# A change to a kernel

A Trainium2 kernel in raw Bass. Each change is traced through the code before it is run; then its result is given, and at the end why.

## The inputs

From the reference program:

~~~python
kernel_name = 'mk_audio_tower_d2_tok_audfeat512_r4_7dc85b'
~~~

The reference program's inputs, by name, type and shape:

~~~text
x: float32 [8, 64, 750]
L0_tok_weight: float32 [128, 64, 9]
L0_tok_bias: float32 [128]
L0_attn_Wq: float32 [128, 64]
L0_attn_bq: float32 [64]
L0_attn_Wk: float32 [128, 64]
L0_attn_bk: float32 [64]
L0_attn_Wv: float32 [128, 128]
L0_attn_bv: float32 [128]
L0_attn_gamma: float32 [128]
L0_attn_beta: float32 [128]
L0_ffn_Wr: float32 [128, 8]
L0_ffn_W1: float32 [8, 128, 512]
L0_ffn_b1: float32 [8, 512]
L0_ffn_W2: float32 [8, 512, 128]
L0_ffn_b2: float32 [8, 128]
L1_attn_Wq: float32 [128, 128]
L1_attn_bq: float32 [128]
L1_attn_Wk: float32 [128, 128]
L1_attn_bk: float32 [128]
L1_attn_Wv: float32 [128, 128]
L1_attn_bv: float32 [128]
L1_attn_Wo: float32 [128, 128]
L1_attn_bo: float32 [128]
L1_ffn_Wr: float32 [128, 8]
L1_ffn_br: float32 [8]
L1_ffn_W1: float32 [8, 128, 512]
L1_ffn_b1: float32 [8, 512]
L1_ffn_W2: float32 [8, 512, 128]
L1_ffn_b2: float32 [8, 128]
~~~

## The kernel

This version passes the check below. Parts that the changes do not touch are left out, as marked.

~~~python
from contextlib import ExitStack
import concourse.bass as bass
import concourse.mybir as mybir
import numpy as np
F32, BF16, FP16 = mybir.dt.float32, mybir.dt.bfloat16, mybir.dt.float16
I32 = mybir.dt.int32
ALU = mybir.AluOpType
ACT = mybir.ActivationFunctionType
AX = mybir.AxisListType
class Tensors:
    pass
BATCH, C_IN, SEQ = 8, 64, 750
D = 128
TAPS, PAD = 9, 4
TAP_PAIRS = (TAPS + 1) // 2
TILE = 125
TILES = SEQ // TILE
PAIRS = TILES // 2
HALF = SEQ // 2
TOKENS = BATCH * SEQ
ALL_TILES = BATCH * TILES
# ... lines 22 to 30 left out
MAX_TILES = TOKENS // 128 + EXPERTS
# ... lines 32 to 37 left out
F_TILES = HIDDEN // 128
# ... lines 39 to 44 left out
def constants(nc, ctx):
    T = Tensors()
    T.resid = ctx.enter_context(nc.sbuf_tensor("resid", [TILE, ALL_TILES, D], F32))
    T.ident = ctx.enter_context(nc.sbuf_tensor("ident", [128, 128], F32))
    T.ident16 = ctx.enter_context(nc.sbuf_tensor("ident16", [128, 128], BF16))
    T.minus_half = ctx.enter_context(nc.sbuf_tensor("minus_half", [128, 8], F32))
    T.expert_start = ctx.enter_context(nc.sbuf_tensor("expert_start", [128, 1], I32))
    T.partition = ctx.enter_context(nc.sbuf_tensor("partition", [128, 1], I32))
    T.chunk_of = ctx.enter_context(nc.sbuf_tensor("chunk_of", [128, 1], I32))
    T.start_of = ctx.enter_context(nc.sbuf_tensor("start_of", [128, EXPERTS], F32))
    T.steps = ctx.enter_context(nc.sbuf_tensor("steps", [128, HALF + 1], FP16))
    T.slot_row = ctx.enter_context(nc.sbuf_tensor("slot_row", [128, CAPACITY], F32))
    T.slot_col = ctx.enter_context(nc.sbuf_tensor("slot_col", [128, EXPERTS * SLOT_TILES], F32))
    T.blank = ctx.enter_context(nc.sbuf_tensor("blank", [128, ROW1], F32))
    T.zeros = ctx.enter_context(nc.sbuf_tensor("zeros", [128, 128], F32))
    T.center = ctx.enter_context(nc.sbuf_tensor("center", [128, 128], F32))
    T.tile_table = ctx.enter_context(nc.sbuf_tensor("tile_table", [1, 2, MAX_TILES], I32))
    T.again = ctx.enter_context(nc.sbuf_tensor("rows_taken_again", [128, MAX_TILES], F32))
    T.blanks_stored = ctx.enter_context(nc.semaphore("blanks_stored"))
    T.h3_loaded = [ctx.enter_context(nc.semaphore(f"h3_loaded_{n}")) for n in range(3)]
    return T
def load_residual(sp, T, rows, n, semaphore):
    sp.dma_start(T.resid[:, n * TILES:(n + 1) * TILES, :],
                 rows[n * SEQ:(n + 1) * SEQ, :].rearrange("(p i) d -> p i d", i=TILES)).then_inc(semaphore, 16)
def late_weights(nc, ctx, T):
    def sb(name, shape):
        return ctx.enter_context(nc.sbuf_tensor(name, shape, F32))
    T.wq_sb, T.wk_sb, T.wv_sb = sb("d_w_q", [D, D]), sb("d_w_k", [D, D]), sb("d_w_v", [D, D + EXPERTS])
    T.bq_sb, T.bk_sb = sb("d_b_q", [D, 1]), sb("d_b_k", [D, 1])
    T.bv_sb, T.bo_sb = sb("d_b_v", [TILE, D]), sb("d_b_o", [TILE, D])
    T.wo_sb = sb("d_w_o", [D, D + EXPERTS])
    T.wr_sb = sb("d_w_r", [D, EXPERTS])
    T.br_sb = sb("d_b_r", [TILE, EXPERTS])
    T.w1_sb = sb("experts_w1", [D, EXPERTS, ROW_W1])
    T.w2_sb = sb("experts_w2", [128, EXPERTS * F_TILES * D])
    T.b2_sb = sb("e_b2", [128, EXPERTS * D])
    T.weights_loaded = ctx.enter_context(nc.semaphore("late_weights_loaded"))
    T.LOADS = 13
# ... lines 83 to 95 left out
def prepare(nc, T):
    with ExitStack() as ctx:
        filled = ctx.enter_context(nc.semaphore("filled"))
        made = ctx.enter_context(nc.semaphore("identities_made"))
        block = ctx.enter_context(nc.Block())
        @block.gpsimd
        def _(pool):
# ... lines 103 to 106 left out
            for m in (T.ident, T.ident16):
# ... lines 108 to 114 left out
        def _(dve):
            dve.wait_ge(made, 4)
            dve.tensor_scalar(T.center[:], T.ident[:], -1.0 / D, None, ALU.add)
# ... lines 118 to 121 left out
def conv_and_causal_attention(nc, T, x, conv_w, conv_b, wq, bq, wk, bk, wv, bv, gamma, beta, wr,
                              h2_rows, x2_rows, logits_rows, a1, f1, moe_rows):
    with ExitStack() as ctx:
        def sb(name, shape, dt=F32):
            return ctx.enter_context(nc.sbuf_tensor(name, shape, dt))
        def sem(name):
            return ctx.enter_context(nc.semaphore(name))
        CONV_LOADS, LOADS = 3, 9
        xpad = sb("xpad", [128, SEQ + 2 * PAD])
# ... lines 131 to 133 left out
        w_v = sb("w_v", [D, D])
        b_qk = sb("b_qk", [2 * D_ATT, 1])
        b_v = sb("b_v", [TILE, D])
        gam = sb("gam", [TILE, D])
# ... lines 138 to 145 stand in the diff
        v = sb("v", [TILE, 2, TILES, D])
        probs = sb("probs", [TILE, 2, TILES, TILE])
        probsT = sb("probsT", [TILE, TILES, TILE])
        neg_max = sb("neg_max", [TILE, TILES])
        row_sum = sb("row_sum", [TILE, TILES])
        row_inv = sb("row_inv", [TILE, TILES])
        y = sb("y", [TILE, 2 * TILES, D])
        z = sb("z", [TILE, TILES, D])
        hb = sb("hb", [TILE, TILES, D])
        x2 = sb("x2", [TILE, TILES, D])
        x2T = sb("x2T", [D, SEQ])
# ... lines 157 to 160 left out
        rs1 = sb("rs1", [TILE, TILES])
        nm1 = sb("nm1", [TILE, TILES])
        shift1 = sb("shift1", [TILE, TILES])
        st2 = sb("st2", [TILE, TILES, 6])
        mv2 = sb("mv2", [TILE, TILES, 2])
        ve2 = sb("ve2", [TILE, TILES])
        rs2 = sb("rs2", [TILE, TILES])
        st3 = sb("st3", [TILE, TILES, 6])
        mv3 = sb("mv3", [TILE, TILES, 2])
        ve3 = sb("ve3", [TILE, TILES])
        rs3 = sb("rs3", [TILE, TILES])
        ps = ctx.enter_context(nc.psum_tensor("ps", [128, 8, 512], F32))
# ... lines 173 to 179 stand in the diff
        conv_loaded, weights_loaded = sem("conv_loaded"), sem("weights_loaded")
        pads_zero = sem("pads_zero")
        mask_made = sem("mask_made")
        x_loaded = sem("x_loaded")
        make_done, make_read = sem("make_done"), sem("make_read")
        close_done, close_read = sem("close_done"), sem("close_read")
# ... lines 186 to 192 stand in the diff
        probs_ready = sem("probs_ready")
        probsT_done = sem("probsT_done")
        probsT_ready = sem("probsT_ready")
        pv_done = sem("pv_done")
        y_ready = sem("y_ready")
        ve2_done, rs2_done = sem("ve2_done"), sem("rs2_done")
        hb_ready = sem("hb_ready")
        h2_ready = sem("h2_ready")
        ve3_done, rs3_done = sem("ve3_done"), sem("rs3_done")
        x2_ready = sem("x2_ready")
        h2_stored, x2_stored, logits_stored = sem("h2_stored"), sem("x2_stored"), sem("logits_stored")
        block = ctx.enter_context(nc.Block())
        def wait(eng, semaphore, value):
# ... lines 206 to 212 stand in the diff
            sp.dma_start(xpad[0:C_IN, PAD:PAD + SEQ], src).then_inc(x_loaded, 16)
            sp.dma_start(xpad[C_IN:128, PAD - 1:PAD - 1 + SEQ], src).then_inc(x_loaded, 16)
        @block.sync
        def _(sp):
# ... lines 217 to 222 left out
            for dst, src in ((w_qk[:, 0:D_ATT], wq), (w_qk[:, D_ATT:], wk), (w_v[:], wv),
# ... lines 224 to 226 left out
                             (bet[:], beta.partition_broadcast(TILE))):
                sp.dma_start(dst, src).then_inc(weights_loaded, 16)
            sp.wait_ge(mask_made, 1)
            with nc.allow_non_contiguous_dma(reason="8 columns of 128"):
                sp.dma_start(w_r[:, 0:EXPERTS], wr).then_inc(weights_loaded, 16)
            def step(b, has_make, has_attend, has_close):
                if has_make:
                    if not (isinstance(b, int) and b == BATCH - 2):
                        src = x_rows(b + 2)
                        sp.wait_ge(make_done, MAKES * (b + 1) + PAIRS)
                        load_x(sp, src)
                if has_close:
                    c = b - 1
                    row, tile = sp.snap(SEQ * c), sp.snap(TILES * c)
                    sp.wait_ge(x2_ready, PAIRS * (c + 1))
                    sp.dma_start(tile_layout(x2_rows[bass.ds(row, SEQ), :]), x2[:]).then_inc(x2_stored, 16)
                    sp.dma_start(tile_layout(h2_rows[bass.ds(row, SEQ), :]),
                                 T.resid[:, bass.ds(tile, TILES), :]).then_inc(h2_stored, 16)
            step(-1, True, False, False)
            step(0, True, True, False)
            load_late_weights(nc, sp, T, a1, f1)
            store_blanks(sp, T, moe_rows)
            step(1, True, True, True)
            with sp.Fori(2, BATCH - 2) as b:
                step(b, True, True, True)
            step(BATCH - 2, True, True, True)
            step(BATCH - 1, False, True, True)
            step(BATCH, False, False, True)
            sp.wait_ge(x2_stored, 16 * BATCH)
            sp.wait_ge(h2_stored, 16 * BATCH)
            sp.wait_ge(logits_stored, 16 * BATCH)
        @block.tensor
        def _(pe):
            def make(b, n):
# ... lines 261 to 267 stand in the diff
                    for i in (2 * n, 2 * n + 1):
                        for m in range(TAP_PAIRS):
                            at = TILE * i + 2 * m
                            mm = pe.matmul(bank[0:TILE, D * (i % 2):D * (i % 2) + D], xpad[:, at:at + TILE],
                                           w_conv[:, m, :], start=(m == 0), stop=(m == TAP_PAIRS - 1))
                elif n < 6:
# ... lines 274 to 280 stand in the diff
                mm.then_inc(make_done, 1)
            def close(b, n):
                wait(pe, close_read, CLOSES * b + min(n, 3))
                if n < 3:
                    pe.wait_ge(x2_ready, PAIRS * b + n + 1)
                    for i in (2 * n, 2 * n + 1):
                        mm = pe.transpose(ps_close[:, 128 * (i % 2):128 * (i % 2) + TILE], x2[:, i, :], T.ident[0:TILE, 0:TILE])
                else:
                    h = n - 3
                    mm = pe.matmul((ps_close, ps_make)[h][:, 0:HALF], w_r[:], x2T[:, h * HALF:(h + 1) * HALF], start=True, stop=True)
# ... lines 291 to 305 stand in the diff
                    if lo >= hi:
                        continue
                    pe.matmul(bank[0:TILE, lo:hi, 0:TILE], qT[:, i * TILE:(i + 1) * TILE],
                              kT[:, lo * TILE:hi * TILE], start=True, stop=(hi <= i))
                pe.matmul(bank[0:TILE, i, 0:TILE], T.ident16[0:TILE, 0:TILE], causal[0:TILE, :],
                          start=False, stop=True).then_inc(scores_done, 1)
            def turn_probs(b, i):
                n = TILES * b + i
                if i == 0:
                    pe.wait_ge(v_ready, b + 1)
                pe.wait_ge(probs_ready, n + 1)
                wait(pe, probsT_ready, n)
                for j in range(min(4, i + 1)):
                    mm = pe.transpose(ps_probsT[:, j, 0:TILE], probs[:, i % 2, j, :], T.ident[0:TILE, 0:TILE])
                if i == 4:
                    wait(pe, close_read, CLOSES * (b - 1))
                    if not (isinstance(b, int) and b == BATCH - 1):
                        pe.wait_ge(make_read, MAKES * (b + 1) + PAIRS)
                for j in range(4, i + 1):
                    mm = pe.transpose(ps_probsT_last[:, j - 4, 0:TILE], probs[:, i % 2, j, :], T.ident[0:TILE, 0:TILE])
# ... lines 326 to 337 stand in the diff
            def step(b, has_make, has_attend, has_close):
                for i in range(TILES):
                    if has_attend and i < TILES - 1:
# ... lines 341 to 348 stand in the diff
                        make(b + 1, 3)
                    if has_attend:
# ... lines 351 to 363 stand in the diff
                if has_close:
                    close(b - 1, 3)
                    close(b - 1, 4)
            pe.wait_ge(conv_loaded, 16 * CONV_LOADS)
            pe.wait_ge(mask_made, 6)
            step(-1, True, False, False)
            step(0, True, True, False)
            step(1, True, True, True)
            with pe.Fori(2, BATCH - 1) as b:
                step(b, True, True, True)
            step(BATCH - 1, False, True, True)
            step(BATCH, False, False, True)
        @block.scalar
        def _(act):
            def move_pair(done, count, to, bank, g, read):
                act.wait_ge(done, count)
                act.copy(to[:, 2 * g * TILE:(2 * g + 2) * TILE].rearrange("p (s t) -> p s t", s=2),
                         bank[:, 0:256].rearrange("p (s t) -> p s t", s=2)[:, :, 0:TILE]).then_inc(read, 1)
            def exp(b, i):
                act.wait_ge(max_done, TILES * b + i + 1)
                act.activation(probs[:, i % 2, 0:i + 1, :], ps_scores[i % 2][0:TILE, 0:i + 1, 0:TILE], ACT.Exp,
                               bias=neg_max[:, i:i + 1], accum_out=row_sum[:, i:i + 1]).then_inc(probs_ready, 1)
            def norm(b, to, rs, shift, rs_done, ready):
# ... lines 387 to 393 stand in the diff
            def step(b, has_make, has_attend, has_close):
                for i in range(TILES):
                    if has_make and i == 5:
                        move_pair(make_done, MAKES * (b + 1) + 4, xnT, ps_make, 0, make_read)
                    if has_attend:
                        act.wait_ge(probsT_done, TILES * b + i + 1)
                        m = min(4, i + 1)
                        copy = act.copy(probsT[:, 0:m, :], ps_probsT[:, 0:m, 0:TILE])
                        if i >= 4:
                            copy = act.copy(probsT[:, 4:i + 1, :], ps_probsT_last[:, 0:i - 3, 0:TILE])
                        copy.then_inc(probsT_ready, 1)
# ... lines 405 to 424 stand in the diff
                    wait(act, logits_stored, 16 * (b - 1))
                    for h in range(2):
                        act.wait_ge(close_done, CLOSES * (b - 1) + 4 + h)
                        act.copy(logits[:, h, :], (ps_close, ps_make)[h][0:8, 0:HALF]).then_inc(close_read, 1)
                    act.wait_ge(close_read, CLOSES * b)
                    act.dma_start(logits_rows[:, bass.ds(SEQ * (b - 1), SEQ)],
                                  logits[:].rearrange("e a t -> e (a t)")).then_inc(logits_stored, 16)
            act.wait_ge(weights_loaded, 16 * LOADS)
            step(-1, True, False, False)
            step(0, True, True, False)
            step(1, True, True, True)
            with act.Fori(2, BATCH - 1) as b:
                step(b, True, True, True)
            step(BATCH - 1, False, True, True)
            step(BATCH, False, False, True)
        @block.gpsimd
        def _(pool):
            pool.memset(xpad[:], 0.0).then_inc(pads_zero, 1)
# ... lines 443 to 454 left out
            def rsqrt(var_done, count, rs, ve, done, nm=None, shift=None):
                pool.wait_ge(var_done, count)
                last = pool.tensor_tensor(rs[:], ve[:], T.minus_half[0:TILE, 0:TILES], ALU.pow)
                if nm is not None:
                    pool.drain()
# ... lines 460 to 479 stand in the diff
            step(1, True, True, True)
            with pool.Fori(2, BATCH - 1) as b:
                step(b, True, True, True)
            step(BATCH - 1, False, True, True)
            step(BATCH, False, False, True)
        @block.vector
        def _(dve):
            def resid_tile(n):
                return T.resid[:, bass.ds(n, 1), :].rearrange("p a d -> p (a d)")
            def stats(src_of, tiles, st):
                dve.drain()
                for t in tiles:
                    dve.bn_stats(st[:, t, :], src_of(t))
            def collect(st, mv, ve, ve_done, nm=None):
                dve.drain()
                for t in range(TILES):
                    dve.bn_aggr(mv[:, t, :], st[:, t, :])
                dve.drain()
                if nm is not None:
                    dve.tensor_scalar(nm[:], mv[:, :, 0], -1.0, None, ALU.mult)
                dve.tensor_scalar(ve[:], mv[:, :, 1], LN_EPS, None, ALU.add).then_inc(ve_done, 1)
            def take_conv(b, i):
                if 1 <= i <= 3:
                    g = i - 1
                    dve.wait_ge(make_done, MAKES * b + g + 1)
                    dve.tensor_tensor(T.resid[:, bass.ds(TILES * b + 2 * g, 2), :],
                                      (ps_close if g == 1 else ps_make)[0:TILE, 0:2 * D].rearrange("p (s d) -> p s d", d=D),
                                      b_conv[:, :].unsqueeze(1).to_broadcast([TILE, 2, D]), ALU.add).then_inc(make_read, 1)
                    stats(lambda t: resid_tile(TILES * b + t), (2 * g, 2 * g + 1), st1)
            def project(b):
                dve.wait_ge(v_done, b + 1)
                wait(dve, pv_done, TILES * (b - 1))
                dve.tensor_tensor(v[:, bass.ds(b % 2, 1), :, :].rearrange("p a (s i) d -> p (a s) i d", s=2),
                                  ps_v.rearrange("p s (i d) -> p s i d", d=D),
                                  b_v[:, :].unsqueeze(1).unsqueeze(1).to_broadcast([TILE, 2, 3, D]), ALU.add).then_inc(v_ready, 1)
# ... lines 515 to 518 left out
            def y_tile(b, i):
                return y[:, bass.ds(b % 2 * TILES + i, 1), :].rearrange("p a d -> p (a d)")
            def finish(b, i):
                n = TILES * b + i
                dve.wait_ge(probs_ready, n + 1)
                dve.reciprocal(row_inv[:, i:i + 1], row_sum[:, i:i + 1])
                if i == 0:
                    dve.drain()
# ... lines 527 to 541 stand in the diff
                    dve.drain()
                    dve.wait_ge(rs2_done, b + 1)
                    dve.wait_ge(hb_ready, b + 1)
                    for t in range(TILES):
                        dve.scalar_tensor_tensor(resid_tile(TILES * b + t), z[:, t, :], rs2[:, t:t + 1], hb[:, t, :],
                                                 ALU.mult, ALU.add).then_inc(h2_ready, 1)
                if i == 2:
                    stats(lambda t: resid_tile(TILES * b + t), range(TILES), st3)
                if i == 4:
                    collect(st3, mv3, ve3, ve3_done)
                if i == 5:
                    dve.wait_ge(rs3_done, b + 1)
                    wait(dve, x2_stored, 16 * b)
                    wait(dve, close_done, CLOSES * (b - 1) + 3)
                    for t in range(TILES):
                        norm = dve.tensor_scalar(x2[:, t, :], resid_tile(TILES * b + t), mv3[:, t, 0:1], rs3[:, t:t + 1],
                                                 ALU.subtract, ALU.mult)
                        if t % 2:
                            norm.then_inc(x2_ready, 1)
            def step(b, has_make, has_attend, has_close):
                for i in range(TILES):
                    if has_attend and i < TILES - 1:
# ... lines 564 to 577 stand in the diff
                    project(b + 1)
                    negmax(b + 1, 0)
            dve.wait_ge(conv_loaded, 16 * CONV_LOADS)
            step(-1, True, False, False)
            step(0, True, True, False)
            step(1, True, True, True)
            with dve.Fori(2, BATCH - 1) as b:
                step(b, True, True, True)
            step(BATCH - 1, False, True, True)
            step(BATCH, False, False, True)
def select_tokens(nc, T, logits_rows, x2_rows):
    with ExitStack() as ctx:
        def sb(name, shape, dt=F32):
            return ctx.enter_context(nc.sbuf_tensor(name, shape, dt))
        def sem(name):
            return ctx.enter_context(nc.semaphore(name))
# ... lines 594 to 604 left out
        before = sb("chunks_before", [128, EXPERTS, CHUNKS])
# ... lines 606 to 629 left out
        ps = ctx.enter_context(nc.psum_tensor("p_ps", [128, 8, 512], F32))
# ... lines 631 to 650 left out
        def _(pool):
# ... lines 652 to 667 left out
            pool.affine_select(out=step_back[:], in_=T.ident[:], compare_op=ALU.not_equal, fill=-1.0, base=1,
# ... lines 669 to 675 left out
        def _(pe):
            pe.wait_ge(d, 1)
            pe.transpose(ps[0:1, 0, 0:128], own_max[:], T.ident[:]).then_inc(pe_s, 1)
# ... lines 679 to 685 left out
            for k in range(3):
                mm = pe.transpose(ps[0:TILE, 3, 128 * k:128 * k + 128], p[:, k * TILE:(k + 1) * TILE], T.ident[:])
            mm.then_inc(pe_s, 1)
            with pe.Fori(0, SEARCHES // TURN) as it:
# ... lines 690 to 707 left out
        def _(dve):
# ... lines 709 to 713 left out
            dve.tensor_copy(max_spread[:], max_row[:, :].unsqueeze(2).to_broadcast([1, EXPERTS, CHUNKS])).then_inc(d, 1)
# ... lines 715 to 729 left out
            with dve.Fori(0, SEARCHES // TURN) as it:
                for j in range(TURN):
# ... lines 732 to 744 left out
                    dve.scalar_tensor_tensor(trials[:], steps[:], digit_bits[:, 0:1], found[:, :].to_broadcast([128, 3]),
# ... lines 746 to 775 left out
def experts_by_token_choice(nc, T, x2_rows, h2_rows, w1, b1, w2, b2):
    GROUP = 4
    GROUPS = EXPERTS * CAPACITY // (GROUP * 128)
    RING = 4
    LOOK_AHEAD = 3
    PER_EXPERT = GROUPS // EXPERTS
    with ExitStack() as ctx:
        def sb(name, shape, dt=F32):
            return ctx.enter_context(nc.sbuf_tensor(name, shape, dt))
        def sem(name):
            return ctx.enter_context(nc.semaphore(name))
# ... lines 787 to 800 left out
        ps = ctx.enter_context(nc.psum_tensor("c_ps", [128, 8, 512], F32))
# ... lines 802 to 814 left out
        def wait(eng, semaphore, value):
            if not isinstance(value, int) or value > 0:
                eng.wait_ge(semaphore, value)
# ... lines 818 to 830 left out
        def _(pool):
            def gather(G):
                r = G % RING
                wait(pool, y_scaled, G - RING + 1)
                for i in range(GROUP):
                    pool.wait_ge(ids_ready, GROUP * G + i + 1)
                    pool.indirect_dma_start(
                        out=xs[:, r, i, :], out_offset=None, in_=x2_rows[:, :],
                        in_offset=bass.IndirectOffsetOnAxis(ap=ids[:, r, i:i + 1], axis=0)).then_inc(gathered[r], 16)
            def scatter(G):
# ... lines 841 to 844 left out
                for i in range(GROUP):
                    pool.indirect_dma_start(
                        out=h2_rows[:, :], out_offset=bass.IndirectOffsetOnAxis(ap=ids_out[:, G % RING, i:i + 1], axis=0),
# ... lines 848 to 857 left out
        def _(pe):
# ... lines 859 to 867 left out
            def turn_x(G):
                pe.wait_ge(gathered[G % RING], 64 * (G // RING + 1))
                wait(pe, xT_ready, G)
                for i in range(GROUP):
                    mm = pe.transpose(ps_x[:, 128 * i:128 * i + 128], xs[:, G % RING, i, 0:D], T.ident[:])
                mm.then_inc(xT_done, 1)
# ... lines 874 to 881 left out
            def output(G):
                pe.wait_ge(h_ready, F_TILES * (G + 1))
                wait(pe, y_read, G - 1)
                for i in range(GROUP):
                    for f in range(F_TILES):
                        mm = pe.matmul(ps_y[:, G % 2, 128 * i:128 * i + 128], hT[:, G % 2, f, 128 * i:128 * i + 128],
                                       w2_sb[G // PER_EXPERT % 2][:, f, :], start=(f == 0), stop=(f == F_TILES - 1))
                mm.then_inc(y_done, 1)
# ... lines 890 to 917 left out
        def _(dve):
# ... lines 919 to 934 left out
            def scale(G):
# ... lines 936 to 938 left out
                dve.tensor_tensor(ysum[:], ps_y[:, G % 2, :].rearrange("p (i d) -> p i d", d=D),
                                  b2_sb[e % 2][:, :].unsqueeze(1).to_broadcast([128, GROUP, D]), ALU.add).then_inc(y_read, 1)
# ... lines 941 to 943 left out
                dve.tensor_tensor(ys[:, r], ysum[:], xs[:, r, :, D + e:D + e + 1].to_broadcast([128, GROUP, D]),
# ... lines 945 to 952 left out
def sigmoid_attention(nc, ctx, T, ps, h3_rows, split_q, split_k, moe_rows):
    def sb(name, shape, dt=F32):
        return ctx.enter_context(nc.sbuf_tensor(name, shape, dt))
    def sem(name):
        return ctx.enter_context(nc.semaphore(name))
    STEPS = 2 * STEPS_OF_GROUP
    GROUP_HEADS = HEADS // 2
# ... lines 960 to 962 left out
    MAKES = ("T0", "T1", "Q0", "Q1", "K0", "K1")
# ... lines 964 to 970 left out
    WIDE = D + EXPERTS
    H = PAIRS
    xn = sb("d_xn", [TILE, TILES, D])
    xnT = sb("d_xnT", [D, SEQ])
    rest = sb("d_rest", [D, 2, SEQ])
    parts = sb("d_parts", [D, 2, PARTS, SEQ], BF16)
    qs = sb("d_qs", [HEAD_D * SLOTS, HEADS, SEQ], BF16)
    ks = sb("d_ks", [HEAD_D * SLOTS, HEADS, SEQ], BF16)
# ... lines 979 to 981 left out
    ao = sb("d_ao", [128, SEQ])
    hb = sb("d_hb", [TILE, TILES, D])
# ... lines 984 to 990 left out
    st1, st2 = sb("d_st1", [TILE, TILES, 6]), sb("d_st2", [TILE, TILES, 6])
    mv1, mv2 = sb("d_mv1", [TILE, TILES, 2]), sb("d_mv2", [TILE, TILES, 2])
    ve1, ve2 = sb("d_ve1", [TILE, TILES]), sb("d_ve2", [TILE, TILES])
    rs1, rs2 = sb("d_rs1", [TILE, TILES]), sb("d_rs2", [TILE, TILES])
    logits = sb("d_logits", [TILE, H, EXPERTS])
    best = sb("d_best", [TILE, H])
    first = sb("d_first", [TILE, H, EXPERTS])
# ... lines 998 to 1011 left out
    spare, back, passed, before = table("spare"), table("back"), table("passed"), table("before")
# ... lines 1013 to 1021 left out
    ve1_done, rs1_done = sem("d_ve1_done"), sem("d_rs1_done")
    ve2_done, rs2_done = sem("d_ve2_done"), sem("d_rs2_done")
    xn_ready = sem("d_xn_ready")
# ... lines 1025 to 1030 left out
    v_ready = sem("d_v_ready")
    scores_done, weights_ready = sem("d_scores_done"), sem("d_weights_ready")
    av_done, ao_ready = sem("d_av_done"), sem("d_ao_ready")
    hb_ready, h4_ready = sem("d_hb_ready"), sem("d_h4_ready")
# ... lines 1035 to 1040 left out
    def wait(eng, semaphore, value):
        if not isinstance(value, int) or value > 0:
            eng.wait_ge(semaphore, value)
    def shown(b):
        return b + 1 < BATCH, b + 2 < BATCH, b >= 1
    def side_products():
        numbers = {}
        names = [(0, name) for name in FIRST]
        for b in range(BATCH - 1):
            names += [(b + 1, name) for name in MAKES]
# ... lines 1051 to 1069 left out
    def load_stack(eng, b, which, g):
# ... lines 1071 to 1073 left out
        to, stored, firsts = ((qs, split_q, (0, 0, 0)), (ks, split_k, (0, 1, 2)))[which]
        stored_rows = stored.rearrange("s (r h) t -> (s r) h t", h=HEADS)
        R = HEAD_D
        for at, n, first_part in zip((0, 3, 5), (3, 2, 1), firsts):
            eng.dma_start(to[R * at:R * (at + n), heads, :], stored_rows[R * first_part:R * (first_part + n), heads, :])\
# ... lines 1079 to 1094 left out
    def tensor(pe):
        def by_blocks(out, lhsT, rhs, columns, **flags):
            for c in range(0, columns, 32):
                end = min(c + 32, columns)
                mm = pe.matmul(out[c:end], lhsT[:, c:end], rhs, tile_position=(0, c), **flags)
            return mm
# ... lines 1101 to 1103 left out
        def turn(b, n):
            bank = begin(b, f"T{n}")
            pe.wait_ge(xn_ready, 2 * b + n + 1)
            for i in range(H):
                mm = pe.transpose(bank[:, 128 * i:128 * i + TILE], xn[:, H * n + i, :], T.ident[0:TILE, 0:TILE])
            mm.then_inc(side_done, 1)
        def project(b, name, lo, hi):
            bank = begin(b, name)
            w, h = {"Q": T.wq_sb, "K": T.wk_sb}[name[0]], int(name[1])
            mm = by_blocks(bank[:, lo:hi], w[:], xnT[:, h * HALF + lo:h * HALF + hi], D, start=True, stop=True)
            if hi == HALF:
                mm.then_inc(side_done, 1)
        def value_tile(b, n, i):
            bank = begin(b, f"V{n}")
            at = TILE * (H * n + i)
            mm = by_blocks(bank[0:TILE, WIDE * i:WIDE * i + WIDE], xnT[:, at:at + TILE], T.wv_sb[:], TILE,
                           start=True, stop=True)
            if i == H - 1:
                mm.then_inc(side_done, 1)
        def output_tile(b, half, i):
            bank = begin(b, f"W{half}")
            pe.wait_ge(ao_ready, 2 * b + half + 1)
            at = HALF * half + TILE * i
            mm = by_blocks(bank[0:TILE, WIDE * i:WIDE * i + WIDE], ao[:, at:at + TILE], T.wo_sb[:], TILE,
                           start=True, stop=True)
            if i == H - 1:
                mm.then_inc(side_done, 1)
        def counts(b, half):
            bank = begin(b, f"C{half}")
            pe.wait_ge(chosen_ready, 2 * b + half + 1)
            which = chosen[:].rearrange("p i e -> p (i e)")
            pe.matmul(bank[0:TILE, 0:H * EXPERTS], earlier[:], which, start=True, stop=True)
            pe.matmul(bank[:, 64:64 + H * EXPERTS], ones[:], which, start=True, stop=True).then_inc(side_done, 1)
        def beside(b, s):
            has_make, _, has_close = shown(b)
            for name, piece in (PIECES_AT[s] if has_make else LAST_PIECES_AT.get(s, ())):
# ... lines 1140 to 1146 left out
                if kind == "C" and has_close:
                    counts(b - 1, n)
                if name == "W1" and has_close:
                    output_tile(b - 1, 1, piece)
                if name == "W0" and (s > 0 or has_close):
                    output_tile(b if s > 0 else b - 1, 0, piece)
        def scores(b, s, u):
# ... lines 1154 to 1157 left out
            for j in range(2):
                head = GROUP_HEADS * g + 2 * u + j
                mm = by_blocks(ps_scores[u][:, j, :], ks[:, head, i * TILE:(i + 1) * TILE],
                               qs[:, head, half * HALF:(half + 1) * HALF], TILE, start=True, stop=True)
            mm.then_inc(scores_done, 1)
        def values(b, s, u):
            g, half, i = s // STEPS_OF_GROUP, s % STEPS_OF_GROUP // TILES, s % TILES
            begins = g == 0 and i == 0
            if u == 0:
                if s % STEPS_OF_GROUP == 0:
                    pe.wait_ge(v_ready, 2 * b + g + 1)
                if begins:
                    wait(pe, ao_ready, 2 * b + half - 1)
                pe.wait_ge(weights_ready, 2 * (STEPS * b + s) + 2)
            columns = (slice(0, CUT), slice(CUT, HALF))[u]
            if begins:
                if u == 1:
                    return
                columns = slice(0, HALF)
            for j in range(GROUP_HEADS):
                mm = pe.matmul(ps_ao[half][32 * j:32 * j + 32, columns], v_wide[:, i, GROUP_HEADS * g + j, :],
                               weights[:, s % WEIGHT_RING, j, columns], start=begins,
                               stop=(g == 1 and i == TILES - 1 and u == 1), tile_position=(0, 32 * j))
            if u == 1 or begins:
                mm.then_inc(av_done, 1)
# ... lines 1183 to 1195 left out
        pe.transpose(ps[:, 1, 0:D], T.wo_sb[:, 0:D], T.ident[:]).then_inc(route_done, 1)
        pe.transpose(ps[:, 2, 0:TILE], T.bo_sb[:], T.ident[0:TILE, 0:TILE]).then_inc(route_done, 1)
# ... lines 1198 to 1224 left out
        for n in range(2):
            mm = pe.matmul(ps[0:1, 0, 64 * n:64 * n + MAX_TILES], of_tile[:, n:n + 1], T.ident[0:MAX_TILES, 0:MAX_TILES],
                           start=True, stop=True)
        mm.then_inc(table_turned, 1)
        pe.wait_ge(back_ready, 1)
        pe.matmul(ps[:, 3, 0:MAX_TILES], ones_f[:], back_of[:], start=True, stop=True).then_inc(table_turned, 1)
    def scalar(act):
# ... lines 1232 to 1246 left out
        for n, (to, src) in enumerate(((wo_turned[:], ps[:, 1, 0:D]), (bo_turned[:], ps[:, 2, 0:TILE]),
# ... lines 1248 to 1250 left out
            act.copy(to, src).then_inc(route_read, 1)
# ... lines 1252 to 1262 left out
    def gpsimd(pool):
# ... lines 1264 to 1274 left out
        def add_bias(b, half):
            wait(pool, h4_ready, 2 * (b - 1) + half + 1)
            pool.tensor_tensor(half_of(hb, half), T.resid[:, bass.ds(TILES * b + H * half, H), :],
                               T.bo_sb[:, :].unsqueeze(1).to_broadcast([TILE, H, D]), ALU.add).then_inc(hb_ready, 1)
        def close_rsqrt(b, half):
            pool.wait_ge(ve2_done, 2 * b + half + 1)
            pool.tensor_tensor(half_of(rs2, half), half_of(ve2, half), T.minus_half[0:TILE, 0:H], ALU.pow).then_inc(rs2_done, 1)
            pool.wait_ge(rs2_done, 2 * b + half + 1)
            if (b, half) != (BATCH - 1, 1):
                for t in range(H * half, H * half + H):
                    norm = pool.tensor_scalar(rows[:, t, 0:D], rows[:, t, D:2 * D], mv2[:, t, 0:1], rs2[:, t:t + 1],
                                              ALU.subtract, ALU.mult)
                norm.then_inc(rows_ready, 1)
        def prepare_rsqrt(b):
            pool.wait_ge(ve1_done, b + 1)
            pool.tensor_tensor(rs1[:], ve1[:], T.minus_half[0:TILE, 0:TILES], ALU.pow).then_inc(rs1_done, 1)
            pool.wait_ge(rs1_done, b + 1)
            pool.tensor_tensor(std[:, b % 2, :], ve1[:], rs1[:], ALU.mult).then_inc(std_ready, 1)
        def prepare_norm(b):
            pool.wait_ge(side_done, side[b - 1, "T1"] + 1)
            for t in range(TILES):
                norm = pool.tensor_scalar(xn[:, t, :], T.resid[:, TILES * b + t, :], mv1[:, t, 0:1], rs1[:, t:t + 1],
# ... lines 1297 to 1308 left out
        def step(b):
            has_make, has_prepare, has_close = shown(b)
# ... lines 1311 to 1342 left out
    def vector(dve):
# ... lines 1344 to 1365 left out
        def take_projected(b, name):
            bank = made(b, name)
# ... lines 1368 to 1609 left out
def experts_by_router(nc, ctx, T, ps, attention, moe_rows, w1_sb, w2_sb, b2_sb, out_rows):
    RING = 6
    TURNS = MAX_TILES // RING
    assert TURNS * RING == MAX_TILES
    def sb(name, shape, dt=F32):
        return ctx.enter_context(nc.sbuf_tensor(name, shape, dt))
    def sem(name):
        return ctx.enter_context(nc.semaphore(name))
# ... lines 1618 to 1636 left out
    def wait(eng, semaphore, value):
        if not isinstance(value, int) or value > 0:
            eng.wait_ge(semaphore, value)
# ... lines 1640 to 1751 left out
        def finish(it, r):
            j = RING * it + r
            dve.wait_ge(base_ready, j + 1)
            dve.wait_ge(y_done, j + 1)
            dve.tensor_tensor(out[r][:], ps_y[r % 2], base[r % 2][:], ALU.add).then_inc(out_ready, 1)
# ... lines 1757 to 1767 left out
def second_layer(nc, T, h3_rows, split_q, split_k, moe_rows, out_rows):
    with ExitStack() as ctx:
        ps = ctx.enter_context(nc.psum_tensor("d_ps", [128, 8, 512], F32))
# ... lines 1771 to 1803 left out
        T = constants(nc, ctx)
# ... lines 1805 to 1843 left out
~~~

## The check

Each version is built for the chip and then run in the instruction-level simulator with its race detector on. The run must end, and the outputs must be finite and agree with the reference within bounds. A version can fail by a data race, a semaphore race, a deadlock, NaN or inf, wrong values, a read of memory that it has not written, or a refusal by the build. The simulator fills memory that was never written with NaN and refuses most reads of bytes that still belong to an earlier tile.

## Change 1, to the kernel above

~~~diff
--- before.py
+++ after.py
@@ -138,8 +138,7 @@
         bet = sb("bet", [TILE, D])
         w_r = sb("w_r", [D, 128])
         causal = sb("causal", [128, TILE], BF16)
-        xn = sb("xn", [TILE, TILES, D])
-        xn_kept = sb("xn_kept", [TILE, 2, TILES, D])
+        xn = sb("xn", [TILE, 2, TILES, D])
         xnT = sb("xnT", [D, SEQ])
         qT = sb("qT", [128, SEQ])
         kT = sb("kT", [128, SEQ])
@@ -173,7 +172,7 @@
         ps_scores = [ps[:, 2 * n:2 * n + 2, :].rearrange("p a (s d) -> p (a s) d", d=128) for n in range(2)]
         ps_probsT = ps[0:TILE, 4, :].rearrange("p (s d) -> p s d", d=128)
         ps_probsT_last = ps[0:TILE, 7, 0:256].rearrange("p (s d) -> p s d", d=128)
-        ps_out = ps[0:TILE, 5, 0:D]
+        ps_out = [ps[0:TILE, 1 if i == 4 else 5, 0:D] for i in range(TILES)]
         ps_v = ps[0:TILE, 4:6, 0:3 * D]
         ps_make, ps_close = ps[:, 6, :], ps[:, 7, :]
         MAKES, CLOSES = 8, 5
@@ -186,7 +185,6 @@
         ve1_done = sem("ve1_done")
         rs1_done = sem("rs1_done")
         xn_ready = sem("xn_ready")
-        xn_kept_ready = sem("xn_kept_ready")
         v_done, v_ready = sem("v_done"), sem("v_ready")
         scores_done = sem("scores_done")
         max_done = sem("max_done")
@@ -206,7 +204,9 @@
             if not isinstance(value, int) or value > 0:
                 eng.wait_ge(semaphore, value)
         def make_bank(n):
-            return {1: ps_close, 5: ps[:, 3, :], 7: ps[:, 2, :]}.get(n, ps_make)
+            return {1: ps_close, 4: ps[:, 0, :], 5: ps[:, 3, :], 7: ps[:, 2, :]}.get(n, ps_make)
+        def xn_tile(b, i):
+            return xn[:, bass.ds(b % 2, 1), i, :].rearrange("p a d -> p (a d)")
         def x_rows(b):
             return x[bass.ds(b, 1)].rearrange("a c t -> (a c) t")
         def load_x(sp, src):
@@ -261,7 +261,7 @@
                 bank = make_bank(n)
                 if n < 2:
                     wait(pe, close_read, CLOSES * (b - 2))
-                wait(pe, make_read, MAKES * b + (0, 0, 1, 3, 4, 4, 6, 6)[n])
+                wait(pe, make_read, MAKES * b + (0, 0, 1, 3, 3, 3, 6, 6)[n])
                 if n < 3:
                     if n == 0:
                         pe.wait_ge(x_loaded, 32 * (b + 1))
@@ -274,7 +274,7 @@
                     g = n - 3
                     pe.wait_ge(xn_ready, PAIRS * b + g + 1)
                     for i in (2 * g, 2 * g + 1):
-                        mm = pe.transpose(bank[:, 128 * (i % 2):128 * (i % 2) + TILE], xn[:, i, :], T.ident[0:TILE, 0:TILE])
+                        mm = pe.transpose(bank[:, 128 * (i % 2):128 * (i % 2) + TILE], xn_tile(b, i), T.ident[0:TILE, 0:TILE])
                 else:
                     h = n - 6
                     mm = pe.matmul(bank[:, 0:HALF], w_qk[:], xnT[:, h * HALF:(h + 1) * HALF], start=True, stop=True)
@@ -291,15 +291,15 @@
                 mm.then_inc(close_done, 1)
             def project_v(b):
                 wait(pe, probsT_ready, TILES * b)
-                wait(pe, y_ready, TILES * b - 1)
+                wait(pe, y_ready, TILES * b)
                 for i in range(TILES):
                     mm = pe.matmul(ps_v[:, i // 3, D * (i % 3):D * (i % 3) + D], xnT[:, i * TILE:(i + 1) * TILE], w_v[:],
                                    start=True, stop=True)
                 mm.then_inc(v_done, 1)
             def scores(b, i):
                 n = TILES * b + i
-                if i == 0:
-                    pe.wait_ge(make_read, MAKES * (b + 1))
+                if i in (0, 3):
+                    pe.wait_ge(make_read, MAKES * b + (MAKES - 1 if i == 0 else MAKES))
                 wait(pe, probs_ready, n - 1)
                 bank = ps_scores[i % 2]
                 for lo, hi in ((0, min(4, i + 1)), (4, i + 1)):
@@ -326,12 +326,11 @@
                 mm.then_inc(probsT_done, 1)
             def values(b, i):
                 n = TILES * b + i
-                if i == TILES - 1 and not (isinstance(b, int) and b == BATCH - 1):
-                    pe.wait_ge(v_ready, b + 2)
                 pe.wait_ge(probsT_ready, n + 1)
-                wait(pe, y_ready, n)
+                if i != 4:
+                    wait(pe, y_ready, n - (i == 5))
                 for j in range(i + 1):
-                    mm = pe.matmul(ps_out, probsT[:, j, :],
+                    mm = pe.matmul(ps_out[i], probsT[:, j, :],
                                    v[:, bass.ds(b % 2, 1), j, :].rearrange("p a d -> p (a d)"),
                                    start=(j == 0), stop=(j == i))
                 mm.then_inc(pv_done, 1)
@@ -341,8 +340,6 @@
                         scores(b, i + 1)
                     if i > 0 and has_attend:
                         values(b, i - 1)
-                    if i == 0 and has_close:
-                        values(b - 1, TILES - 1)
                     if has_make and i < 3:
                         make(b + 1, i)
                     if has_make and i == 5:
@@ -351,13 +348,16 @@
                         turn_probs(b, i)
                 if not has_attend and has_make:
                     pe.wait_ge(weights_loaded, 16 * LOADS)
-                if has_attend and has_close:
-                    pe.wait_ge(probsT_ready, TILES * (b + 1))
-                for n in (4, 5, 6, 7):
-                    if has_make:
-                        make(b + 1, n)
-                    if has_close and n < 7:
-                        close(b - 1, n - 4)
+                if has_make:
+                    make(b + 1, 4)
+                    make(b + 1, 5)
+                if has_attend:
+                    values(b, TILES - 1)
+                for n in range(3):
+                    if has_close:
+                        close(b - 1, n)
+                    if has_make and n < 2:
+                        make(b + 1, 6 + n)
                 if has_make:
                     project_v(b + 1)
                     scores(b + 1, 0)
@@ -387,7 +387,7 @@
                 act.wait_ge(rs_done, b + 1)
                 first = act.snap(TILES * b)
                 for t in range(TILES):
-                    step = act.activation(to[:, t, :], T.resid[:, bass.ds(first + t, 1), :].rearrange("p a d -> p (a d)"),
+                    step = act.activation(to(t), T.resid[:, bass.ds(first + t, 1), :].rearrange("p a d -> p (a d)"),
                                           ACT.Identity, bias=shift[:, t:t + 1], scale=rs[:, t:t + 1])
                     if t % 2:
                         step.then_inc(ready, 1)
@@ -405,20 +405,20 @@
                     if has_attend and i < TILES - 1:
                         exp(b, i + 1)
                     if has_make and i == 4:
-                        wait(act, xn_kept_ready, b + 1)
-                        wait(act, make_done, MAKES * b + 6)
-                        norm(b + 1, xn, rs1, shift1, rs1_done, xn_ready)
-                for n in (4, 5, 6, 7):
-                    if has_make and n < 6:
+                        wait(act, y_ready, TILES * b)
+                        norm(b + 1, lambda t: xn_tile(b + 1, t), rs1, shift1, rs1_done, xn_ready)
+                for n in (4, 5):
+                    if has_make:
                         move_pair(make_done, MAKES * (b + 1) + n + 1, xnT, make_bank(n), n - 3, make_read)
-                    if has_make and n >= 6:
+                for n in (6, 7, 8):
+                    if has_close:
+                        move_pair(close_done, CLOSES * (b - 1) + n - 5, x2T, ps_close, n - 6, close_read)
+                    if has_make and n < 8:
                         columns = slice((n - 6) * HALF, (n - 5) * HALF)
                         act.wait_ge(make_done, MAKES * (b + 1) + n + 1)
                         act.activation(qT[0:D_ATT, columns], make_bank(n)[0:D_ATT, 0:HALF], ACT.Identity, bias=b_qk[0:D_ATT, 0:1])
                         act.activation(kT[0:D_ATT, columns], make_bank(n)[D_ATT:, 0:HALF], ACT.Identity, bias=b_qk[D_ATT:, 0:1])\
                             .then_inc(make_read, 1)
-                    if has_close and n < 7:
-                        move_pair(close_done, CLOSES * (b - 1) + n - 3, x2T, ps_close, n - 4, close_read)
                 if has_make:
                     exp(b + 1, 0)
                 if has_close:
@@ -460,20 +460,16 @@
                     last = pool.tensor_tensor(shift[:], nm[:], rs[:], ALU.mult)
                 last.then_inc(done, 1)
             def step(b, has_make, has_attend, has_close):
-                if has_close:
-                    c = b - 1
-                    wait(pool, h2_ready, TILES * c)
-                    pool.tensor_tensor(hb[:], T.resid[:, bass.ds(TILES * c, TILES), :],
-                                       bet[:, :].unsqueeze(1).to_broadcast([TILE, TILES, D]), ALU.add).then_inc(hb_ready, 1)
-                    rsqrt(ve2_done, b, rs2, ve2, rs2_done)
                 if has_make:
                     rsqrt(ve1_done, b + 2, rs1, ve1, rs1_done, nm1, shift1)
                 if has_close:
                     rsqrt(ve3_done, b, rs3, ve3, rs3_done)
-                if has_make:
-                    pool.wait_ge(xn_ready, PAIRS * (b + 2))
-                    pool.tensor_copy(xn_kept[:, bass.ds((b + 1) % 2, 1), :, :].rearrange("p a i d -> p (a i) d"), xn[:])\
-                        .then_inc(xn_kept_ready, 1)
+                if has_attend:
+                    wait(pool, x2_ready, PAIRS * b)
+                    wait(pool, h2_ready, TILES * b)
+                    pool.tensor_tensor(hb[:], T.resid[:, bass.ds(TILES * b, TILES), :],
+                                       bet[:, :].unsqueeze(1).to_broadcast([TILE, TILES, D]), ALU.add).then_inc(hb_ready, 1)
+                    rsqrt(ve2_done, b + 1, rs2, ve2, rs2_done)
             step(-1, True, False, False)
             pool.wait_ge(weights_loaded, 16 * LOADS)
             step(0, True, True, False)
@@ -527,15 +523,12 @@
                 else:
                     stats(lambda t: y_tile(b, t), (i - 1,), st2)
                 if i == 0:
-                    dve.wait_ge(xn_kept_ready, b + 1)
+                    dve.wait_ge(xn_ready, PAIRS * (b + 1))
                 dve.wait_ge(pv_done, n + 1)
-                dve.scalar_tensor_tensor(y_tile(b, i), ps_out, row_inv[:, i:i + 1],
-                                         xn_kept[:, bass.ds(b % 2, 1), i, :].rearrange("p a d -> p (a d)"),
+                dve.scalar_tensor_tensor(y_tile(b, i), ps_out[i], row_inv[:, i:i + 1], xn_tile(b, i),
                                          ALU.mult, ALU.add).then_inc(y_ready, 1)
             def close(b, i):
                 if i == 0:
-                    stats(lambda t: y_tile(b, t), (TILES - 1,), st2)
-                    collect(st2, mv2, ve2, ve2_done)
                     for t in range(TILES):
                         dve.scalar_tensor_tensor(z[:, t, :], y_tile(b, t), mv2[:, t, 0:1], gam[:], ALU.subtract, ALU.mult)
                 if i == 1:
@@ -564,14 +557,16 @@
                         negmax(b, i + 1)
                     if has_attend and i > 0:
                         finish(b, i - 1)
-                    if has_close and i == 0:
-                        finish(b - 1, TILES - 1)
                     if has_make:
                         take_conv(b + 1, i)
                     if has_close:
                         close(b - 1, i)
                     if has_make and i == 3:
                         collect(st1, mv1, ve1, ve1_done, nm1)
+                if has_attend:
+                    finish(b, TILES - 1)
+                    stats(lambda t: y_tile(b, t), (TILES - 1,), st2)
+                    collect(st2, mv2, ve2, ve2_done)
                 if has_make:
                     if not has_attend:
                         dve.wait_ge(weights_loaded, 16 * LOADS)
~~~

### Trace

1. Hunks in order.
- `xn` becomes `[TILE, 2, TILES, D]` and `xn_kept` goes.
- `ps_out` becomes a list: bank 1 for i=4, else bank 5.
- `xn_kept_ready` goes.
- `make_bank(4)` becomes bank 0; `xn_tile` is new.
- `make_read` offsets become `(0,0,1,3,3,3,6,6)`.
- The transpose reads `xn_tile(b, i)`.
- `project_v` waits `y_ready` for `TILES * b`.
- `scores` waits `make_read` for 8b+7 at i=0 and for 8b+8 at i=3.
- `values` loses its `v_ready` wait, and its `y_ready` wait changes.
- PE `step`: `values(b, 5)` moves to the end of its own step, and the make/close order changes.
- ACT: `to(t)`, `norm` waits on `y_ready`, and the move order changes.
- Pool: the `hb` add and the second rsqrt move to the step of b; the xn copy goes.
- DVE: `finish(b, 5)`, its stats and `collect` move to the end of step b.

2. Space and operands. `xn_kept` went and `xn` doubled, so SBUF use falls by one [TILE, TILES, D] buffer. The new outputs `ps[0:TILE, 1, 0:D]` and `ps[:, 0, :]` each lie in one bank and are written by TensorE. `xn_tile` slices with `bass.ds(b % 2, 1)`, the form already used for `v`. Nothing here gives ground for a refusal.

3. Does ACT overwrite an `xn` slot that is still being read? `norm(b+1, ...)` writes slot (b+1)%2, last read by `finish(b-1, *)`. `wait(act, y_ready, TILES * b)` counts all six of those reads. The PE transposes of that slot belong to batch b-1, and their results were moved by ACT itself after `make_done`. The reader `finish(b, 0)` waits `xn_ready` for `PAIRS * (b + 1)`. This closes.

4. Does `make(b+1, 4)` in bank 0, or `make(b+1, 5)` in bank 3, hit scores still in use? `turn_probs(b, 5)` runs before both on PE and waits `probs_ready` for 6b+6, so exp(b,4) and exp(b,5) have read their banks. Those exps wait on `max_done`, so negmax is past as well. Safe.

5. Is `values(b, 4)` in bank 1 safe without the `y_ready` wait? Column tile 4 of `ps_scores[0]` lies in bank 1. `turn_probs(b, 4)` had waited `probs_ready` for 6b+5, so exp(b,4) is finished. The following writer of bank 1 is `scores(b+1, 4)`, issued after `project_v(b+1)`, which waits `y_ready` for 6(b+1), so `finish(b, 4)` has read. `values(b, 5)` returns to bank 5 with `y_ready` at least 6b+4, so `finish(b, 3)` has read bank 5.

6. The removed PE wait `probsT_ready, TILES * (b+1)` guarded bank 7 against `close`. `values(b, 5)` now precedes `close(b-1, 0)` and waits `probsT_ready` for 6b+6, the same count.

7. What replaces the full `make_read` wait in `scores`? Before, `scores(b, 0)` waited for 8(b+1), meaning the results of all eight makes read. Now it waits for 8b+7, and the eighth read is awaited only by `scores(b, 3)`. Data first: `qT`/`kT` columns 0..374 come from make 6, and tiles 0, 1 and 2 end at column 375, so they need only that half. The operands are covered.

8. The bank of make 7 is another matter. `make_bank(7)` is `ps[:, 2, :]`, and `ps_scores[1]` is banks 2 and 3. `scores(b, 1)` writes bank 2, tiles 0 and 1 (two 125-column pieces). Which line makes it wait until ACT has read make 7 out of bank 2?

Trip b=0, by hand on PE:
- step(-1): `make(0, 4)`, `make(0, 5)`, `make(0, 6)` after `make_read` reaches 6, then `make(0, 7)`, also after 6, into bank 2 columns 0..374.
- `project_v(0)`: its `probsT_ready` and `y_ready` values are 0, so it has no wait.
- `scores(0, 0)`: waits `make_read` for 7, the read of make 6, and writes bank 0.
- step(0), i=0: `scores(0, 1)`. `i in (0, 3)` is false. `wait(pe, probs_ready, n - 1)` has n=1, value 0, so nothing is emitted. It writes bank 2 at once.

On ACT, the n=6 pass increments `make_read` to 7, and only then does the n=7 pass wait `make_done` for 8 and run two activations reading `make_bank(7)[0:D_ATT, 0:HALF]` and `[D_ATT:, 0:HALF]`. The eighth increment follows the second. So 7 permits `scores(0, 1)` while both reads of bank 2 are still to come; the bytes overlap. `start=True` there overwrites the unread Q/K projection.

9. Could an indirect line close it? `close(b-1, 3)` waits `close_read` for 5(b-1)+3, raised by ACT's move in the n=8 pass, issued after the make 7 activations. It stands before the next step's `scores(b+1, 1)`, and ScalarE is a strict FIFO, so from step(1) on there is cover. In step(-1) and step(0) `has_close` is False and no close is issued. Thus `scores(0, 1)` has no cover. `scores(1, 1)` waits `probs_ready` for 6, which is exp(0,5); ACT issues that before make 7 of batch 1 is read, so it too is uncovered. PE's own order says nothing about ACT's reads.

10. The Trainium skill's PSUM page says the hardware does not arbitrate between two engines on one bank and quadrant, and that semaphores must guard it. That is the situation in bank 2.

11. Remaining: deadlock. `hb` of step b waits `x2_ready` 3b and `h2_ready` 6b, both raised by DVE within step b's close, which needs `hb_ready` b and `rs2_done` b from Pool's preceding step. DVE's `finish(b, 5)` needs `values(b, 5)`, which PE issues before the closes. PE's `close(b-1, 0)` needs `x2_ready`, raised at DVE i=5. No cycle appears. `make_read` counts 0..2 come from DVE, and ACT's follow through `make(3)`'s wait for 3, so the increments are ordered.

12. Weighing. The riskier-looking `xn` slots and bank 1 close. What remains is the unordered pair on bank 2, between `scores(0, 1)` and the reads of make 7, on the first batch and on every schedule; wrong values would only follow from it. The forecast is a data race as the first failure.

Verdict before the run: it fails with a data race (chance of passing: 4 in 100).

### Result

The version was refused by the build.

~~~text
AssertionError: a register-held lhsT / LDWEIGHTS address is not supported with float32 operands
  line 258, in conv_and_causal_attention: @block.tensor
  line 373, in _: step(b, True, True, True)
  line 346, in step: make(b + 1, 3)
  line 277, in make: mm = pe.transpose(bank[:, 128 * (i % 2):128 * (i % 2) + TILE], xn_tile(b, i), T.ident[0:TILE, 0:TILE])
~~~

## Trying a fix

The message refuses a float32 stationary operand whose address sits in a register. Its line 373 is `step(b, True, True, True)`; from there line 346 calls `make(b + 1, 3)`, and line 277 transposes `xn_tile(b, i)`. Under `pe.Fori`, `b` is a register value, so `bass.ds(b % 2, 1)` puts the slot into the stationary address. Steps -1, 0 and 1 passed because `b` was a Python int there. `v` uses the same slice legally, as moving operand; step 2 missed that difference. The repair must give PE a constant slot per trip. Unrolling PE's five trips does that, and keeps the two `xn` slots without a copy; five being odd, pairing trips would leave one over. The bank 2 overlap of step 8 stands behind the refusal, so `scores` must await the eighth read at i=1.

~~~diff
--- before.py
+++ after.py
@@ -299,5 +299,5 @@
             def scores(b, i):
                 n = TILES * b + i
-                if i in (0, 3):
+                if i in (0, 1):
                     pe.wait_ge(make_read, MAKES * b + (MAKES - 1 if i == 0 else MAKES))
                 wait(pe, probs_ready, n - 1)
@@ -370,5 +370,5 @@
             step(0, True, True, False)
             step(1, True, True, True)
-            with pe.Fori(2, BATCH - 1) as b:
+            for b in range(2, BATCH - 1):
                 step(b, True, True, True)
             step(BATCH - 1, False, True, True)
~~~

With `b` an int for 2 to 6, every PE address and count is constant, and no engine's counts change. `scores(b, 1)` now waits for 8b+8, so bank 2 has been read; ACT raises that count after `make(b, 7)`, which PE issued earlier, so no cycle arises. The later i=3 wait is implied. Remaining risk: ACT, Pool and DVE bodies follow PE and were not yet built, and the moved rsqrt orders are untested. Chance of passing: 83 in 100.

The patched version passed the check.

The patched version passes the check and so cures the fault. The build now accepts PE's operands, and the run, not made on a chip, shows no race. It gives up PE's register loop and the early issue of `scores(0, 1)` and `scores(1, 1)`. From b=2 on, `close(b - 2, 3)` already held PE until ACT had read make 7 of batch b, and `scores(b, 2)` already waited `probs_ready` for `exp(b, 0)`, which ACT issues after those reads. The bank 2 hunk was not tested alone. "must await the eighth read at i=1" is too strong: the full wait at i=0, as before the change, would also do.

## Why change 1 failed

The rule that decides the case is that a float32 stationary operand needs an address fixed at build time; it comes from the build's assertion alone. A transpose is `in.T @ identity`, so its input takes the stationary place. Before change 1, the same register loop transposed `xn[:, i, :]`, a fixed address, and the register-sliced `xn_kept` was touched only by Pool and DVE.

On a chip. The build refuses this version, so no program exists and nothing reaches a chip.

The trace in hindsight. Step 2 went wrong. It passed `bass.ds(b % 2, 1)` as "the form already used for `v`" without checking which operand `v` is. In `values`, the stationary operand is `probsT[:, j, :]`, at a fixed address, and `v` is the moving one, so the precedent did not carry over.

The printed PE code gave the hint. The stationary operands in the loop, such as `probs[:, i % 2, j, :]`, `x2[:, i, :]` and `xnT[:, ...]`, are indexed by Python integers, and the removed `xn_kept` copy kept the register index out of PE's transposes.

Steps 8 and 9 named a second fault: `scores(0, 1)` and `scores(1, 1)` writing bank 2 without the wait for the eighth `make_read` of their batch. The counts hold on recounting, but no run showed the race. Step 7 was too strong in saying that the eighth read is awaited only by `scores(b, 3)`: `make(b + 1, 0)` also waits `make_read` for 8b+8, but PE issues it after `scores(b, 1)`, so step 8 still stands. Step 12 forecast this race as the first failure because step 2 had missed the refusal. In the patched version, `if i in (0, 1):` makes `scores(b, 1)` wait for 8b+8.

To carry over. When a change gives a TensorE operand a loop-dependent slot inside a register loop, check whether it is the stationary (lhsT) operand and whether it is float32. A register-sliced moving operand elsewhere is no precedent for it.
